# A change to a kernel

A Trainium2 kernel in Tile for eight cores. Each change is traced through the code before it is run; then its result is given, and at the end why.

## The inputs

From the reference program:

~~~python
kernel_name = 'mk_early_fusion_d1_tok_img768_r4_a2e494'
~~~

The reference program's inputs, by name, type and shape, before any split over the cores:

~~~text
x: bfloat16 [64, 1, 96, 96]
txt: bfloat16 [64, 128, 192]
L0_tok_W: bfloat16 [192, 256]
L0_attn_ln_g: bfloat16 [192]
L0_attn_ln_b: bfloat16 [192]
L0_attn_W_qkv: bfloat16 [192, 576]
L0_attn_b_qkv: bfloat16 [576]
L0_attn_qn_g: bfloat16 [16]
L0_attn_qn_b: bfloat16 [16]
L0_attn_kn_g: bfloat16 [16]
L0_attn_kn_b: bfloat16 [16]
L0_attn_W_proj: bfloat16 [192, 192]
L0_attn_b_proj: bfloat16 [192]
L0_ffn_gumbel_weights: bfloat16 [3]
L0_ffn_n1l_g: bfloat16 [192]
L0_ffn_n1l_b: bfloat16 [192]
L0_ffn_n1s_g: bfloat16 [192]
L0_ffn_n1s_b: bfloat16 [192]
L0_ffn_w_qkv: bfloat16 [192, 576]
L0_ffn_w_proj: bfloat16 [192, 192]
L0_ffn_b_proj: bfloat16 [192]
L0_ffn_n2l_g: bfloat16 [192]
L0_ffn_n2l_b: bfloat16 [192]
L0_ffn_n2s_g: bfloat16 [192]
L0_ffn_n2s_b: bfloat16 [192]
L0_ffn_w_fc1: bfloat16 [192, 768]
L0_ffn_b_fc1: bfloat16 [768]
L0_ffn_w_fc2: bfloat16 [768, 192]
L0_ffn_b_fc2: bfloat16 [192]
~~~

## The kernel

This version passes the check below.

~~~python
from concourse import act_sets, bass, mybir
from concourse.kernels.custom_comms.operand import DstId, remote_transfer
from concourse.libnrt import PhysicalAddress, get_dma_mask_from_physical, logical_to_physical_core_id
from concourse.masks import make_identity
F32 = mybir.dt.float32
BF = mybir.dt.bfloat16
ACTF = mybir.ActivationFunctionType
ALU = mybir.AluOpType
AX = mybir.AxisListType
EPS = 1e-5
DEN_LIMIT = 2.0 ** 62
LN_LIMIT = 42.9
LAG_LN = 2
LAG_DEN = 4
LAG_QH = 0
N_ARMS = 256
SEND_ENGINES = 8
TPARTS = (((0, 128, 0),), ((0, 128, 164),), ((0, 64, 128), (64, 100, 292)))
STAGGER = 7
PREP_AT = 8
MLP_LAG = 0
LN_EXP_SET = [a.name for a in act_sets.SETS].index("natural_log_exp_and_others")
VEC = ["attn_ln_g", "attn_ln_b", "ffn_n1s_g", "ffn_n1s_b", "ffn_n1l_g", "ffn_n1l_b",
       "ffn_n2s_g", "ffn_n2s_b", "ffn_n2l_g", "ffn_n2l_b"]
VI = {n: i for i, n in enumerate(VEC)}
def input_shard_spec():
    return {}
def kernel(tc, ins, outs):
    nc = tc.nc
    W = lambda n: ins["L0_" + n]
    out_d = outs[0]
    pid = nc.sync.partition_id()
    pid_act = nc.scalar.partition_id()
    import contextlib
    from itertools import chain
    def every_other(g):
        for r in g:
            yield r
            yield r
    es = contextlib.ExitStack()
    with es:
        cp = es.enter_context(tc.sbuf_pool(name="const", bufs=1))
        wp = es.enter_context(tc.sbuf_pool(name="work", bufs=2))
        pS = es.enter_context(tc.psum_pool(name="ps", bufs=2))
        pQ = es.enter_context(tc.psum_pool(name="pq", bufs=2))
        pM = es.enter_context(tc.psum_pool(name="pm", bufs=2))
        dp = es.enter_context(tc.tile_pool(name="dram", bufs=2, space=bass.MemoryType.DRAM))
        def c(shape, dt, name):
            return cp.tile(shape, dt, name=name)
        def keep_clock(y):
            nc.tensor.matmul(y, lhsT=ident[:], rhs=sel.rearrange("p r m -> p (r m)")[:, 0:256], start=True, stop=True, skip_group_check=True)
        def ps_s(dt=F32):
            return pS.tile([128, 2, 512], dt, name="s", tag="s")
        def ps_o():
            return pM.tile([128, 512], F32, name="o", tag="m")
        def ps_q(shape, dt=F32):
            return pQ.tile(shape, dt, name="q", tag="q")
        def ps_m(shape, dt=F32):
            return pM.tile(shape, dt, name="m", tag="m")
        nc.scalar.add_instruction(mybir.InstLoadActFuncSet(
            name=nc.get_next_instruction_name(), engine=mybir.EngineType.Activation, act_func_set_id=LN_EXP_SET))
        ident = c([128, 128], BF, "ident")
        make_identity(nc, ident[:])
        ximt = [wp.tile([128, 4352], BF, name="xe", tag="xe", bufs=4) for _ in range(2)]
        xim = [z[:, 0:2304].rearrange("p (n w) -> p n w", n=24) for z in ximt]
        txt = [c([128, 2, 192], BF, f"txt{p}") for p in range(4)]
        h0s = [c([128, 192], F32, f"h0_{p}") for p in range(4)]
        for t in h0s:
            nc.vector.memset(t[:], 0.0)
        def load_img(i, n_act=0):
            for jj in range(8):
                eng, r = (nc.sync, pid) if jj < 8 - n_act else (nc.scalar, pid_act)
                src = ins["x"][bass.ds(r * 4 + (32 if i == 0 else 0), 4)].rearrange("b c (nh i) w -> i (b c nh) w", i=16)
                eng.dma_start(out=xim[i][16 * jj:16 * jj + 16, :, 0:89], in_=src[:, :, jj:jj + 89])
        def load_txt(p):
            off = 32 + 2 * p if p < 2 else 2 * (p - 2)
            src = ins["txt"][bass.ds(pid * 4 + off, 2)].rearrange("b (i t) c -> (b i) (t c)", t=2)
            nc.sync.dma_start(out=txt[p].rearrange("p t c -> p (t c)"), in_=src)
        raws = wp.tile([128, 4352], BF, name="xe", tag="xe", bufs=4)
        wt_raw = raws[:, 0:512].rearrange("p (k n) -> p k n", k=2)
        wq1_raw = raws[:, 512:1664].rearrange("p (k n) -> p k n", k=2)
        wq2_raw = raws[:, 1664:2816].rearrange("p (k n) -> p k n", k=2)
        w1_raw = raws[:, 2816:4352].rearrange("p (k n) -> p k n", k=2)
        vrow = c([16, 192], BF, "vrow")
        brow = ximt[0][:, 2304:2880]
        load_txt(0)
        nc.scalar.dma_start(out=wt_raw[:, 0], in_=W("tok_W")[0:128, :])
        nc.scalar.dma_start(out=wt_raw[0:64, 1], in_=W("tok_W")[128:192, :])
        for n in VEC[:2]:
            nc.scalar.dma_start(out=vrow[VI[n]:VI[n] + 1, :], in_=W(n)[:].unsqueeze(0))
        nc.scalar.dma_start(out=wq1_raw[:, 0], in_=W("attn_W_qkv")[0:128, :])
        nc.scalar.dma_start(out=wq1_raw[0:64, 1], in_=W("attn_W_qkv")[128:192, :])
        nc.scalar.dma_start(out=brow[64:65, :], in_=W("attn_b_qkv")[:].unsqueeze(0))
        load_img(0, 2)
        qkg = c([16, 3], BF, "qkg")
        for i, n in enumerate(["attn_qn_g", "attn_qn_b", "attn_kn_g"]):
            nc.sync.dma_start(out=qkg[:, i:i + 1], in_=W(n)[:].unsqueeze(1))
        for n in VEC[2:]:
            nc.sync.dma_start(out=vrow[VI[n]:VI[n] + 1, :], in_=W(n)[:].unsqueeze(0))
        load_txt(1)
        wp1_raw = c([65, 3, 192], BF, "wp1_raw")
        nc.vector.memset(wp1_raw[64:65, 1:3, :], 0.0)
        nc.gpsimd.dma_start(out=wp1_raw[64:65, 0, :], in_=W("attn_b_proj")[:].unsqueeze(0))
        nc.gpsimd.dma_start(out=wp1_raw[0:64], in_=W("attn_W_proj")[:, :].rearrange("(j p) c -> p j c", p=64))
        nc.gpsimd.dma_start(out=wq2_raw[:, 0], in_=W("ffn_w_qkv")[0:128, :])
        nc.gpsimd.dma_start(out=wq2_raw[0:64, 1], in_=W("ffn_w_qkv")[128:192, :])
        gum = c([128, 3], BF, "gum")
        nc.gpsimd.dma_start(out=gum[:], in_=W("ffn_gumbel_weights")[:].partition_broadcast(128))
        biasr = c([1, 192], BF, "biasr")
        nc.sync.dma_start(out=biasr[:], in_=W("ffn_b_fc2")[:].unsqueeze(0))
        load_img(1)
        load_txt(2)
        load_txt(3)
        wp2_raw = c([65, 3, 192], BF, "wp2_raw")
        nc.vector.memset(wp2_raw[64:65, 1:3, :], 0.0)
        nc.sync.dma_start(out=wp2_raw[64:65, 0, :], in_=W("ffn_b_proj")[:].unsqueeze(0))
        nc.sync.dma_start(out=wp2_raw[0:64], in_=W("ffn_w_proj")[:, :].rearrange("(j p) c -> p j c", p=64))
        nc.sync.dma_start(out=w1_raw[:, 0], in_=W("ffn_w_fc1")[0:128, :])
        nc.sync.dma_start(out=w1_raw[0:64, 1], in_=W("ffn_w_fc1")[128:192, :])
        w2_raw = c([128, 6, 192], BF, "w2_raw")
        nc.sync.dma_start(out=w2_raw[:], in_=W("ffn_w_fc2")[:, :].rearrange("(k p) c -> p k c", p=128))
        b1row = c([6, 128], BF, "b1row")
        nc.sync.dma_start(out=b1row[:], in_=W("ffn_b_fc1")[:].rearrange("(k p) -> k p", p=128))
        epsb = c([128, 1], F32, "epsb")
        nc.vector.memset(epsb[:], EPS)
        ones = c([128, 128], BF, "ones")
        nc.vector.memset(ones[:], 1.0)
        qh = [c([128, 24, 32], BF, f"qh{i}") for i in range(4)]
        for t in qh:
            nc.vector.memset(t[:], 0.0)
        Vt = [c([128, 4, 12, 32], BF, f"V{p}") for p in range(4)]
        for t in Vt:
            nc.vector.memset(t[:, 0:2, :, 16:32], 0.0)
            nc.vector.memset(t[:, 2:4], 0.0)
            nc.vector.memset(t[:, 0:2, 0, 16:17], 1.0)
            nc.vector.memset(t[0:36, 2, 0, 16:17], 1.0)
            nc.vector.memset(t[64:100, 3, 0, 16:17], 1.0)
        OH = c([128, 6, 32], BF, "OH")
        nc.gpsimd.memset(OH[:], 0.0)
        nc.gpsimd.memset(OH[:, 0, 6:32], 1.0)
        for r in range(6):
            nc.gpsimd.memset(OH[:, r, r:r + 1], 1.0)
        OHT = c([128, 3, 32], BF, "OHT")
        nc.gpsimd.memset(OHT[:], 0.0)
        for j in range(3):
            nc.gpsimd.memset(OHT[0:36, j, j:j + 1], 1.0)
            nc.gpsimd.memset(OHT[64:100, j, j + 3:j + 4], 1.0)
        perm = c([65, 128], BF, "perm")
        nc.vector.memset(perm[:], 0.0)
        nc.vector.tensor_copy(perm[0:64].rearrange("p (g d) -> p g d", g=4)[:, :, 0:16],
                              ident[0:64, 0:64].rearrange("p (g d) -> p g d", g=4))
        nc.vector.memset(perm[64:65, 16:17], 1.0)
        rep = c([16, 128], BF, "rep")
        nc.vector.memset(rep[:], 0.0)
        for g in range(4):
            nc.vector.tensor_copy(rep[:, 32 * g:32 * g + 16], ident[0:16, 0:16])
        osb = [c([128, 3, 192], BF, f"osb{p}") for p in range(4)]
        for t in osb:
            nc.gpsimd.memset(t[:, 2, :], 0.0)
        wT = c([128, 2, 192], BF, "wT")
        wt_p = c([128, 2, 256], BF, "wt_p")
        for z, n in ((0, 128), (1, 64)):
            for k in range(2):
                nc.vector.tensor_copy(wt_p[0:n, z, 128 * k:128 * k + 128].rearrange("o (j i) -> o j i", j=8),
                                      wt_raw[0:n, z, :].rearrange("o (i k j) -> o k j i", k=2, j=8)[:, k])
        for k in range(2):
            t = ps_m([128, 192], BF)
            nc.tensor.transpose(t[:, 0:128], wt_p[:, 0, 128 * k:128 * k + 128], ident[:])
            nc.tensor.transpose(t[:, 128:192], wt_p[0:64, 1, 128 * k:128 * k + 128], ident[0:64, 0:64])
            nc.vector.tensor_copy(wT[:, k, :], t[:])
        vcol = c([128, 2, 10], BF, "vcol")
        vcf = c([128, 2, 10], F32, "vcf")
        def vec_cols(n0, n1):
            t = ps_m([128, 2, 16], BF)
            n = n1
            nc.tensor.transpose(t[:, 0, 0:n], vrow[0:n, 0:128], ident[0:n, 0:n])
            nc.tensor.transpose(t[0:64, 1, 0:n], vrow[0:n, 128:192], ident[0:n, 0:n])
            for d in (vcol, vcf):
                nc.vector.tensor_copy(d[:, 0, n0:n1], t[:, 0, n0:n1])
                nc.vector.tensor_copy(d[0:64, 1, n0:n1], t[0:64, 1, n0:n1])
        vec_cols(0, 2)
        WA = c([128, 2, 576], BF, "WA")
        wg = [wp.tile([128, 3, 192], F32, name="x2", tag="x2", bufs=3).rearrange("p a b -> p (a b)") for _ in range(2)]
        nc.vector.memset(wg[1][64:128, :], 0.0)
        nc.scalar.activation(wg[0], wq1_raw[:, 0, :], ACTF.Identity, scale=vcf[:, 0, 0:1])
        nc.scalar.activation(wg[1][0:64, :], wq1_raw[0:64, 1, :], ACTF.Identity, scale=vcf[0:64, 1, 0:1])
        bps = ps_s()
        for n0, n1, b in ((0, 512, 0), (512, 576, 1)):
            nc.tensor.matmul(bps[64:65, b, 0:n1 - n0], lhsT=vcol[:, 0, 1:2], rhs=wq1_raw[:, 0, n0:n1], start=True, stop=False)
            nc.tensor.matmul(bps[64:65, b, 0:n1 - n0], lhsT=vcol[0:64, 1, 1:2], rhs=wq1_raw[0:64, 1, n0:n1], start=False, stop=True)
        nc.vector.tensor_tensor(wg[1][64:65, 0:512], bps[64:65, 0, :], brow[64:65, 0:512], ALU.add)
        nc.vector.tensor_tensor(wg[1][64:65, 512:576], bps[64:65, 1, 0:64], brow[64:65, 512:576], ALU.add)
        cmean = c([128, 2, 24], F32, "cmean")
        for k in range(2):
            wgv = wg[k][:, 0:384].rearrange("p (h d) -> p h d", d=16)
            nc.vector.tensor_reduce(cmean[:, k], wgv, axis=AX.X, op=ALU.add)
            nc.vector.tensor_scalar(cmean[:, k], cmean[:, k], 1.0 / 16, None, op0=ALU.mult)
            nc.vector.tensor_tensor(WA[:, k, 0:384].rearrange("p (h d) -> p h d", d=16), wgv,
                                    cmean[:, k, :].unsqueeze(2).to_broadcast([128, 24, 16]), ALU.subtract)
            nc.scalar.copy(WA[:, k, 384:576], wg[k][:, 384:576])
        qk_ps = ps_m([128, 4])
        nc.tensor.matmul(qk_ps[:, 0:3], lhsT=rep[:], rhs=qkg[:], start=True, stop=True)
        qaff = c([128, 5], F32, "qaff")
        nc.vector.tensor_copy(qaff[:, 0:3], qk_ps[:, 0:3])
        nc.vector.tensor_scalar(qaff[:, 3:5], qaff[:, 0:2], qaff[:, 2:3], 0.25, op0=ALU.mult, op1=ALU.mult)
        def proj_w(raw, dst):
            t = ps_s()
            nc.tensor.matmul(t[:, 0, 0:384], lhsT=perm[:], rhs=raw[:, 0:2, :].rearrange("p j c -> p (j c)"), start=True, stop=True)
            nc.tensor.matmul(t[:, 1, 0:192], lhsT=perm[:], rhs=raw[:, 2, :], start=True, stop=True)
            nc.scalar.copy(dst[:, 0:2, :].rearrange("p j c -> p (j c)"), t[:, 0, 0:384])
            nc.scalar.copy(dst[:, 2, :], t[:, 1, 0:192])
        Wp1 = c([128, 3, 192], BF, "Wp1")
        xh_i = [0]
        lnb = c([128, 2], F32, "lnb")
        nc.vector.memset(lnb[:, 0:1], EPS * EPS)
        nc.vector.memset(lnb[:, 1:2], EPS)
        def rstd_of(mv, double, nm):
            l = wp.tile([128, 3], F32, name="l" + nm, tag="l" + nm)
            r = wp.tile([128, 3], F32, name="r" + nm, tag="r" + nm, bufs=4)
            i = 0 if double else 1
            nc.scalar.activation(l[:], mv[:, :, 1], ACTF.Ln, bias=lnb[:, i:i + 1], scale=(1.0 + EPS) if double else 1.0)
            nc.scalar.activation(r[:], l[:], ACTF.Exp, scale=-0.5)
            return r
        def rstd_newton(mv):
            i32 = mybir.dt.int32
            v = wp.tile([128, 3], F32, name="nv", tag="ls", bufs=2)
            y = wp.tile([128, 3], F32, name="ny", tag="rs", bufs=4)
            t = wp.tile([128, 3], F32, name="nt", tag="ls1", bufs=2)
            nc.vector.tensor_scalar(v[:], mv[:, :, 1], EPS, None, op0=ALU.add)
            nc.vector.tensor_scalar(t[:].bitcast(i32), v[:].bitcast(i32), 1, None, op0=ALU.logical_shift_right)
            nc.vector.tensor_scalar(y[:].bitcast(i32), t[:].bitcast(i32), -1.0, float(0x5F3759DF), op0=ALU.mult, op1=ALU.add)
            nc.vector.tensor_scalar(v[:], v[:], -0.5, None, op0=ALU.mult)
            for _ in range(3):
                nc.vector.tensor_tensor(t[:], y[:], y[:], ALU.mult)
                nc.vector.tensor_tensor(t[:], t[:], v[:], ALU.mult)
                nc.vector.scalar_tensor_tensor(y[:], t[:], 1.5, y[:], op0=ALU.add, op1=ALU.mult)
            return y
        def layernorm(srcs, xT, x2, double, by_image=True, late=0):
            mv = wp.tile([128, 3, 2], F32, name="mv", tag="mv", bufs=4)
            st = wp.tile([128, 3, 6], F32, name="st", tag="st", bufs=4)
            for t in range(3):
                nc.vector.bn_stats(st[:, t, :], srcs[t])
            for t in range(3):
                nc.vector.bn_aggr(mv[:, t, :], st[:, t, :])
            nm = wp.tile([128, 3], F32, name="nm", tag="nm", bufs=4)
            nc.vector.tensor_scalar(nm[:], mv[:, :, 0], -1.0, None, op0=ALU.mult)
            rs = rstd_newton(mv) if late == 3 else rstd_of(mv, double, "s")
            if x2 is not None:
                rs1 = rstd_of(mv, False, "s1")
            yield
            x = wp.tile([128, 3, 256], BF, name="xh", tag="xh", bufs=3)
            nc.gpsimd.memset(x[:, :, 193:256], 0.0)
            nc.gpsimd.memset(x[:, :, 192:193], 1.0)
            for t in range(3):
                eng = nc.vector if late == 3 else nc.gpsimd
                eng.tensor_scalar(x[:, t, 0:192], srcs[t], nm[:, t:t + 1], rs[:, t:t + 1], op0=ALU.add, op1=ALU.mult)
            for _ in range(LAG_LN):
                yield "lag"
            if x2 is not None:
                for t in range(3):
                    nc.gpsimd.tensor_scalar(x2[:, t, :], srcs[t], nm[:, t:t + 1], rs1[:, t:t + 1], op0=ALU.add, op1=ALU.mult)
            whole = ps_s(BF).rearrange("p a n -> p (a n)") if late == 3 else None
            for t in range(3):
                tp = whole[:, 256 * t:256 * t + 256].rearrange("p (k n) -> p k n", k=2) if late == 3 else ps_m([128, 2, 128], BF)
                for k in range(2):
                    nc.tensor.transpose(tp[:, k, :], x[:, t, k * 128:(k + 1) * 128], ident[:])
                if not by_image:
                    n = 128 if t < 2 else 100
                    nc.vector.tensor_copy(xT[:, :, t * 128:t * 128 + n], tp[:, :, 0:n])
                else:
                    c0, n = (64 * t, 64) if t < 2 else (128, 36)
                    nc.vector.tensor_copy(xT.rearrange("p k (a n) -> p k a n", a=2)[:, :, :, c0:c0 + n],
                                          tp.rearrange("p k (a n) -> p k a n", a=2)[:, :, :, 0:n])
            yield
        qh_i = [0]
        def new_xT():
            return wp.tile([128, 2, 328], BF, name="xT", tag="xT", bufs=4)
        def embed(p):
            hp = ps_m([128, 192])
            h0 = h0s[p]
            for a in range(2):
                b0 = (2 * (p % 2) + a) * 6
                for k in range(2):
                    c0 = b0 * 96 + 8 * k
                    lw = xim[p // 2].rearrange("p n w -> p (n w)")[:, c0:c0 + 561:16]
                    nc.tensor.matmul(hp[64 * a:64 * a + 36, :], lhsT=lw, rhs=wT[:, k, :], start=(k == 0), stop=(k == 1))
            for a in range(2):
                nc.vector.tensor_copy(h0[64 * a:64 * a + 36, :], hp[64 * a:64 * a + 36, :])
            yield
        def stage_A(p, st):
            h0 = h0s[p]
            srcs = [txt[p][:, 0, :], txt[p][:, 1, :], h0[:, :]]
            xT = new_xT()
            yield from layernorm(srcs, xT, None, True)
            ssq = wp.tile([128, 3, 24], F32, name="ssq", tag="ssq", bufs=4)
            lnv = wp.tile([128, 3, 24], F32, name="lnv", tag="lnv", bufs=2)
            rst = wp.tile([128, 3, 24], F32, name="rst", tag="rst", bufs=4)
            qT = wp.tile([128, 3, 328], BF, name="qT", tag="qT", bufs=3)
            kT = wp.tile([128, 3, 328], BF, name="kT", tag="kT", bufs=3)
            for t in range(3):
                yield "acq"
                qk = ps_q([128, 384])
                n = 128 if t < 2 else 100
                for r0, r1, c0 in TPARTS[t]:
                    for k, kk in ((0, 128), (1, 128)):
                        nc.tensor.matmul(qk[r0:r1, :], lhsT=xT[0:kk, k, c0:c0 + r1 - r0], rhs=WA[0:kk, k, 0:384], start=(k == 0), stop=(k == 1))
                qkv = qk[0:n].rearrange("p (h d) -> p h d", d=16)
                sq = wp.tile([128, 24, 16], BF, name="sq", tag="sq")
                nc.scalar.activation(sq[0:n], qkv, ACTF.Square)
                nc.vector.tensor_reduce(ssq[0:n, t, :], sq[0:n], axis=AX.X, op=ALU.add)
                value(p, xT, WA[:, :, 384:576], t)
                yield
                nc.scalar.activation(lnv[0:n, t, :], ssq[0:n, t, :], ACTF.Ln, bias=epsb[0:n], scale=1.0 / 16)
                nc.scalar.activation(rst[0:n, t, :], lnv[0:n, t, :], ACTF.Exp, scale=-0.5)
                yield
                q_ = qh[qh_i[0] % 4]
                qh_i[0] += 1
                nc.vector.tensor_tensor(q_[0:n, :, 0:16], qkv, rst[0:n, t, :].unsqueeze(2).to_broadcast([n, 24, 16]), ALU.mult)
                yield "rel"
                for _ in range(LAG_QH):
                    yield "lag"
                tp = ps_m([128, 6, 128], BF)
                for i in range(6):
                    nc.tensor.transpose(tp[:, i, 0:n], q_[0:n, 4 * i:4 * i + 4, :].rearrange("p h d -> p (h d)"), ident[0:n, 0:n])
                if t < 2:
                    qd, kd = qT[:, :, 164 * t:164 * t + 128], kT[:, :, 164 * t:164 * t + 128]
                    qs, ks = tp[:, 0:3, :], tp[:, 3:6, :]
                else:
                    qd, kd = [z.rearrange("p j (a n) -> p j a n", a=2)[:, :, :, 128:164] for z in (qT, kT)]
                    qs, ks = [tp[:, 3 * z:3 * z + 3, :].rearrange("p j (a n) -> p j a n", a=2)[:, :, :, 0:36] for z in range(2)]
                nc.vector.tensor_scalar(qd, qs, qaff[:, 3:4], qaff[:, 4:5], op0=ALU.mult, op1=ALU.add)
                nc.scalar.copy(kd, ks)
                yield
            st.update(srcs=srcs, qT=qT, kT=kT)
        def value(p, xT, w, t):
            vp = ps_m([128, 512])
            keep_clock(vp[:, 0:256])
            vp = vp[:, 0:192]
            n = 128 if t < 2 else 100
            for r0, r1, c0 in TPARTS[t]:
                for k, kk in ((0, 128), (1, 128)):
                    nc.tensor.matmul(vp[r0:r1, :], lhsT=xT[0:kk, k, c0:c0 + r1 - r0], rhs=w[0:kk, k, :], start=(k == 0), stop=(k == 1))
            vv = vp.rearrange("p (h d) -> p h d", d=16)
            if t < 2:
                nc.vector.tensor_copy(Vt[p][:, t, :, 0:16], vv)
            else:
                nc.vector.tensor_copy(Vt[p][0:36, 2, :, 0:16], vv[0:36])
                nc.scalar.copy(Vt[p][64:100, 3, :, 0:16], vv[64:100])
        lrange = c([128, 2, 164], F32, "lrange")
        nc.vector.memset(lrange[:], 0.0)
        flag_i = c([1, 1], mybir.dt.int32, "flag_i")
        def range_flag():
            hi, f = c([128, 1], F32, "hi"), c([128, 1], BF, "flag")
            nc.vector.tensor_scalar(lrange[:, 1], lrange[:, 1], -1.0, None, op0=ALU.mult)
            nc.vector.tensor_reduce(hi[:], lrange.rearrange("p a n -> p (a n)"), axis=AX.X, op=ALU.max)
            nc.vector.tensor_scalar(f[:], hi[:], LN_LIMIT, None, op0=ALU.is_ge)
            n = ps_m([128, 2])
            nc.tensor.matmul(n[0:1, 0:1], lhsT=f[:], rhs=ones[:, 0:1], start=True, stop=True)
            nc.vector.tensor_copy(flag_i[:], n[0:1, 0:1])
        def attention_max(p, st):
            qT, kT = st["qT"], st["kT"]
            Pm = evs[0][:, 0:3936].rearrange("p (a g n) -> p a g n", a=2, g=4)
            Pt = wp.tile([128, 4, 492], BF, name="Pt", tag="Pt", bufs=2)
            nc.vector.memset(Pt[:], 0.0)
            for a in range(2):
                for q0, nq in ((0, 128), (128, 36)):
                    for u in range(2):
                        s = ps_s()
                        for j in range(3):
                            for gg in range(2):
                                g = 2 * u + gg
                                nc.tensor.matmul(s[0:nq, gg, j * 164:(j + 1) * 164],
                                                 lhsT=qT[32 * g:32 * g + 32, j, 164 * a + q0:164 * a + q0 + nq],
                                                 rhs=kT[32 * g:32 * g + 32, j, 164 * a:164 * a + 164],
                                                 start=(j == 0), stop=(j == 2), skip_group_check=True)
                        mx = wp.tile([128, 6], F32, name="mx", tag="mx")
                        sm = wp.tile([128, 6], F32, name="sm", tag="sm")
                        e = evs[1 + u][:, 0:1968].bitcast(F32).rearrange("p (g n) -> p g n", g=2)
                        pn = wp.tile([128, 2, 492], BF, name="RD", tag="RD", bufs=2)
                        for gg in range(2):
                            sv = s[0:nq, gg, 0:492].rearrange("p (j m) -> p j m", j=3)
                            ev_ = e[0:nq, gg].rearrange("p (j m) -> p j m", j=3)
                            m3, s3 = mx[0:nq, 3 * gg:3 * gg + 3], sm[0:nq, 3 * gg:3 * gg + 3]
                            nc.vector.tensor_reduce(m3, sv, axis=AX.X, op=ALU.max)
                            nc.vector.tensor_tensor(ev_, sv, m3.unsqueeze(2).to_broadcast([nq, 3, 164]), ALU.subtract)
                            nc.scalar.activation(ev_, ev_, ACTF.Exp)
                            nc.vector.tensor_reduce(s3, ev_, axis=AX.X, op=ALU.add)
                            nc.vector.reciprocal(s3, s3)
                            nc.vector.tensor_tensor(pn[0:nq, gg].rearrange("p (j m) -> p j m", j=3), ev_,
                                                    s3.unsqueeze(2).to_broadcast([nq, 3, 164]), ALU.mult)
                            for j in range(3):
                                g = 2 * u + gg
                                tp = ps_m([128, 2, 128], BF)
                                nc.tensor.transpose(tp[:, 0, 0:nq], pn[0:nq, gg, j * 164:j * 164 + 128], ident[0:nq, 0:nq])
                                nc.tensor.transpose(tp[64 * a:64 * a + 36, 1, 0:nq], pn[0:nq, gg, j * 164 + 128:j * 164 + 164], ident[0:nq, 0:nq])
                                c0 = j * 164 + q0
                                nc.vector.tensor_copy(Pm[:, a, g, c0:c0 + nq], tp[:, 0, 0:nq])
                                nc.vector.tensor_copy(Pt[64 * a:64 * a + 36, g, c0:c0 + nq], tp[64 * a:64 * a + 36, 1, 0:nq])
            yield
            yield from weighted_values(p, st, Pm, Pt, None)
        def attention(p, st):
            qT, kT = st["qT"], st["kT"]
            big = wp.tile([128, 6, 2, 356], BF, name="big", tag="big", bufs=4)
            bigf = big.rearrange("p k i n -> p (k i n)")[:, 0:3936].rearrange("p (a g n) -> p a g n", a=2, g=4)
            Pm = [bigf[:, 0], bigf[:, 1]]
            for a in range(2):
                P = Pm[a]
                for u in range(2):
                    s = ps_s()
                    keep_clock(s[:, 1, 0:256])
                    for j in range(3):
                        for gg in range(2):
                            g = 2 * u + gg
                            nc.tensor.matmul(s[:, gg, j * 164:(j + 1) * 164],
                                             lhsT=kT[32 * g:32 * g + 32, j, 164 * a:164 * a + 128],
                                             rhs=qT[32 * g:32 * g + 32, j, 164 * a:164 * a + 164],
                                             start=(j == 0), stop=(j == 2), skip_group_check=True)
                    nc.scalar.activation(P[:, 2 * u:2 * u + 2, :], s[:, :, 0:492], ACTF.Exp)
                    yield
            Pt = wp.tile([128, 4, 492], BF, name="Pt", tag="Pt", bufs=2)
            for u in range(2):
                s = ps_s()
                for j in range(3):
                    for a in range(2):
                        m = 64 if a == 0 else 36
                        for gg in range(2):
                            g = 2 * u + gg
                            nc.tensor.matmul(s[64 * a:64 * a + m, gg, j * 164:(j + 1) * 164],
                                             lhsT=kT[32 * g:32 * g + 32, j, 164 * a + 128:164 * a + 128 + m],
                                             rhs=qT[32 * g:32 * g + 32, j, 164 * a:164 * a + 164],
                                             start=(j == 0), stop=(j == 2), skip_group_check=True)
                nc.scalar.activation(Pt[0:100, 2 * u:2 * u + 2, :], s[0:100, :, 0:492], ACTF.Exp)
                yield
            D = ps_o()
            for r in range(6):
                a, j = divmod(r, 3)
                for g in range(4):
                    nc.tensor.matmul(D[32 * g:32 * g + 32, 0:164], lhsT=OH[:, r, :], rhs=Pm[a][:, g, j * 164:(j + 1) * 164],
                                     start=(r == 0), stop=False, skip_group_check=True, tile_position=(0, 32 * g))
            for j in range(3):
                for g in range(4):
                    nc.tensor.matmul(D[32 * g:32 * g + 32, 0:164], lhsT=OHT[0:100, j, :], rhs=Pt[0:100, g, j * 164:(j + 1) * 164],
                                     start=False, stop=(j == 2), skip_group_check=True, tile_position=(0, 32 * g))
            ld = wp.tile([128, 164], F32, name="ld", tag="ld", bufs=2)
            rd = wp.tile([128, 164], BF, name="rd", tag="rd", bufs=3)
            dcl = wp.tile([128, 164], F32, name="dcl", tag="dcl", bufs=2)
            nc.vector.tensor_scalar(dcl[:], D[:, 0:164], 1.0 / DEN_LIMIT, DEN_LIMIT, op0=ALU.max, op1=ALU.min)
            nc.scalar.activation(ld[:], dcl[:], ACTF.Ln)
            nc.vector.tensor_tensor(lrange[:, 0], lrange[:, 0], ld[:], ALU.max)
            nc.vector.tensor_tensor(lrange[:, 1], lrange[:, 1], ld[:], ALU.min)
            nc.scalar.activation(rd[:], ld[:], ACTF.Exp, scale=-1.0)
            direct = p == 3 and "x2" in st
            if not direct:
                R = wp.tile([128, 6, 164], BF, name="RD", tag="RD", bufs=2)
                rdd = dp.tile([4, 32, 164], BF, name="rdd", tag="rdd")
                nc.sync.dma_start(out=rdd.rearrange("g r n -> (g r) n"), in_=rd[:])
                nc.sync.dma_start(out=R[:], in_=rdd[:, 0:6, :].rearrange("g r n -> g (r n)").unsqueeze(1).to_broadcast([4, 32, 984]))
            for _ in range(0 if direct else LAG_DEN):
                yield "lag"
            if direct:
                rp = ps_s()
                for r in range(6):
                    nc.tensor.matmul(rp[:, r // 3, 164 * (r % 3):164 * (r % 3) + 164], lhsT=sel[:, r], rhs=rd[:],
                                     start=(r % 3 == 0), stop=(r % 3 == 2), skip_group_check=True)
                R = wp.tile([128, 6, 164], BF, name="RD", tag="RD", bufs=2)
                nc.scalar.copy(R.rearrange("p (a j) n -> p a (j n)", a=2), rp[:, :, 0:492])
                for _ in weighted_values(p, st, Pm, Pt, R):
                    pass
                nc.scalar.activation(junk[:], R[:, 0, 0:1], ACTF.Gelu)
                range_flag()
                return
            yield from weighted_values(p, st, Pm, Pt, R)
        junk = c([128, 1], BF, "junk")
        sel = c([128, 6, 128], BF, "sel")
        for r in range(6):
            nc.gpsimd.tensor_copy(sel[:, r].rearrange("p (g d) -> p g d", g=4),
                                  ident.rearrange("p (g d) -> p g d", g=4)[:, :, r:r + 1].to_broadcast([128, 4, 32]))
        OT3 = c([128, 3, 356], BF, "OT3")
        x23 = c([128, 3, 192], F32, "x23")
        def weighted_values(p, st, Pm, Pt, R):
            OT = OT3 if p == 3 and "x2" in st else wp.tile([128, 3, 356], BF, name="OT", tag="OT", bufs=2)
            nc.gpsimd.memset(OT[:, :, 292:320], 0.0)
            for a in range(2):
                O = ps_o()
                keep_clock(O[:, 0:256])
                for j in range(3):
                    for g in range(4):
                        h = 4 * j + g
                        nc.tensor.matmul(O[32 * g:32 * g + 32, j * 164:(j + 1) * 164], lhsT=Vt[p][:, a, h, :], rhs=(Pm[a] if R is not None else Pm[:, a])[:, g, j * 164:(j + 1) * 164],
                                         start=(j == 0), stop=False, skip_group_check=True, tile_position=(0, 32 * g))
                for j in range(3):
                    for g in range(4):
                        h = 4 * j + g
                        nc.tensor.matmul(O[32 * g:32 * g + 32, j * 164:(j + 1) * 164], lhsT=Vt[p][0:100, 2 + a, h, :], rhs=Pt[0:100, g, j * 164:(j + 1) * 164],
                                         start=False, stop=(j == 2), skip_group_check=True, tile_position=(0, 32 * g))
                Ov = O[:, 0:492].rearrange("p (j n) -> p j n", j=3)
                o_txt = OT[:, :, 0:256].rearrange("p j (t m) -> p j t m", t=2)[:, :, :, 64 * a:64 * a + 64]
                o_img = OT[:, :, 256 + 64 * a:292 + 64 * a]
                v_txt, v_img = Ov[:, :, 0:128].rearrange("p j (t m) -> p j t m", t=2), Ov[:, :, 128:164]
                if R is None:
                    nc.vector.tensor_copy(o_txt, v_txt)
                    nc.vector.tensor_copy(o_img, v_img)
                else:
                    Ra = R[:, 3 * a:3 * a + 3, :]
                    nc.vector.tensor_tensor(o_txt, v_txt, Ra[:, :, 0:128].rearrange("p j (t m) -> p j t m", t=2), ALU.mult)
                    nc.vector.tensor_tensor(o_img, v_img, Ra[:, :, 128:164], ALU.mult)
                yield
            st["OT"] = OT
        def proj(st, w, resid, dst):
            OT = st["OT"]
            for t in range(3):
                y = ps_m([128, 512])
                if t == 0:
                    keep_clock(y[:, 0:256])
                y = y[:, 0:192]
                n = 128 if t < 2 else 100
                for j in range(3):
                    nc.tensor.matmul(y[0:n, :], lhsT=OT[:, j, 128 * t:128 * t + n], rhs=w[:, j, :], start=(j == 0), stop=(j == 2))
                nc.vector.tensor_tensor(dst[0:n, t, :], y[0:n, :], resid[t][0:n], ALU.add)
            yield
        h1s = [c([128, 3, 192], F32, f"h1_{p}") for p in range(4)]
        for t in h1s:
            nc.gpsimd.memset(t[96:128, 2, :], 0.0)
        def stage_C(p, st):
            h1 = h1s[p]
            grp = 0 if p < 2 else 1
            xT = new_xT()
            x2 = x23 if p == 3 else wp.tile([128, 3, 192], F32, name="x2", tag="x2", bufs=3)
            yield from layernorm([h1[:, t, :] for t in range(3)], xT, x2, True)
            qT = wp.tile([128, 3, 328], BF, name="qT", tag="qT", bufs=3)
            kT = wp.tile([128, 3, 328], BF, name="kT", tag="kT", bufs=3)
            for j in range(3):
                for dst, w in ((qT, Wq2[grp]), (kT, Wk2[grp])):
                    s = ps_m([128, 2, 164])
                    for k, kk in ((0, 128), (1, 128)):
                        lw = w[0:kk, k, j * 128:(j + 1) * 128]
                        nc.tensor.matmul(s.rearrange("p a n -> p (a n)"), lhsT=lw, rhs=xT[0:kk, k, :], start=(k == 0), stop=(k == 1))
                    if dst is qT:
                        nc.vector.tensor_copy(dst[:, j, :], s.rearrange("p a n -> p (a n)"))
                    else:
                        nc.scalar.copy(dst[:, j, :], s.rearrange("p a n -> p (a n)"))
                value(p, xT, Wv2[grp], j)
                yield
            st.update(x2=x2, qT=qT, kT=kT)
        xTE = [c([128, 2, 356], BF, f"xTE{p}") for p in range(4)]
        def stage_E1(p, y2):
            nc.gpsimd.tensor_tensor(h1s[p][:], h1s[p][:], y2[:], ALU.add)
            yield from layernorm([y2[:, t, :] for t in range(3)], xTE[p], None, False, by_image=False, late=p)
        VARIANTS = [(0, (0, 1), 192), (1, (0,), 96), (2, (0,), 64)]
        hTs = {}
        def fc1(grp, v):
            xTs = [xTE[p] for p in ((0, 1) if grp == 0 else (2, 3))]
            ks = VARIANTS[v][1]
            if (grp, v) not in hTs:
                hTs[grp, v] = wp.tile([128, 6, 2, 356], BF, name="big", tag="big", bufs=4)
            h = hTs[grp, v]
            col = v if grp == 0 else 3
            for kh in range(6):
                s = ps_s()
                for i in range(2):
                    for k in ks:
                        lw = W1[grp][:, k, :] if v == 0 else W1m[v]
                        nc.tensor.matmul(s[:, i, 0:356], lhsT=lw[:, kh * 128:(kh + 1) * 128], rhs=xTs[i][:, k, :],
                                         start=(k == 0), stop=(k == ks[-1]))
                nc.scalar.activation(h[:, kh, :, :], s[:, :, 0:356], ACTF.Gelu, bias=b1c[:, kh, col:col + 1])
                yield
        tails = {}
        def fc2(p):
            grp, i = p // 2, p % 2
            variants = VARIANTS if grp == 0 else VARIANTS[:1]
            ya = ps_q([128, 2, 256])
            if grp not in tails:
                tails[grp] = ps_m([128, 2, 256])
            spots = [(0, ya[:, 0]), (1, ya[:, 1]), (2, tails[grp][:, i])]
            for t, y in spots:
                n = 128 if t < 2 else 100
                nc.tensor.matmul(y[0:n, 0:192], lhsT=ones[:, 0:n], rhs=b2r[:, grp, :], start=(t == 0 or t == 2 and i == 0),
                                 stop=False, skip_group_check=True)
            for v, ks, wd in variants:
                w = W2s[v] if grp == 0 else w2_raw
                last = v == variants[-1][0]
                for kh in range(6):
                    for t, y in spots:
                        n = 128 if t < 2 else 100
                        nc.tensor.matmul(y[0:n, 0:wd], lhsT=hTs[grp, v][:, kh, i, 128 * t:128 * t + n], rhs=w[:, kh, 0:wd],
                                         start=False, stop=last and kh == 5, skip_group_check=True)
                    if last and kh == 5:
                        break
                    yield
            for t, y in spots:
                n = 128 if t < 2 else 100
                nc.vector.tensor_tensor(osb[p][0:n, t, :], y[0:n, 0:192], h1s[p][0:n, t, :], ALU.add)
            sends.append(p)
            yield
        sends = []
        def send(cc, p):
            ev = evs[p]
            for arm in tc.SwitchCoreId([mybir.EngineType.Pool], n=N_ARMS):
                to = arm.logical - arm.logical % 8
                rank = arm.logical % 8
                if rank == 0:
                    cc.wait_entry_barrier(synchronizes=[ev[:]])
                    cc.wait_inc(cc.sems[p], 7 * SEND_ENGINES, acquire=[ev[:]])
                else:
                    pd = logical_to_physical_core_id(to, arm.node_id_4, trn_type="TRN2")
                    free = get_dma_mask_from_physical(arm.pa.phys, pd)
                    mine = [e for e in range(16) if free >> e & 1][:SEND_ENGINES]
                    assert len(mine) == SEND_ENGINES
                    pa = PhysicalAddress.from_phys(pd)
                    cc.remote_dma_fused([remote_transfer(
                        dst_ids=[DstId(rid=pa.rid, pnc=pa.pnc)], dma_engine_mask=sum(1 << e for e in mine),
                        remote_sem=cc.sems[p].sem, src=osb[p].rearrange("p t c -> p (t c)"),
                        dst=ev[:, (rank - 1) * 576:rank * 576])])
        def write_out(p):
            lo = 32 if p < 2 else 0
            view = out_d[lo:lo + 32].rearrange("(r f) t c -> f t r c", f=4)
            evv = evs[p][:, 0:4032].rearrange("p (r n) -> p r n", r=7)
            f0 = 2 * (p % 2)
            dst = view[f0:f0 + 2, 36:164].rearrange("a (i t) r c -> a i r t c", t=2).rearrange("a i r t c -> a i r (t c)")
            for a in range(2):
                nc.sync.dma_start(out=dst[a, :, 0], in_=osb[p][64 * a:64 * a + 64, 0:2, :].rearrange("p t c -> p (t c)"))
                nc.sync.dma_start(out=view[f0 + a, 0:36, 0], in_=osb[p][64 * a:64 * a + 36, 2, :])
            for a in range(2):
                nc.sync.dma_start(out=dst[a, :, 1:8], in_=evv[64 * a:64 * a + 64, :, 0:384])
            for a in range(2):
                nc.sync.dma_start(out=view[f0 + a, 0:36, 1:8], in_=evv[64 * a:64 * a + 36, :, 384:576])
        Wq2, Wk2, Wv2, W1, W1m = [], [], [], [], {}
        def prep2():
            vec_cols(2, 10)
            for grp, nm in ((0, "n1s"), (1, "n1l")):
                ig, ib = VI[f"ffn_{nm}_g"], VI[f"ffn_{nm}_b"]
                wq, wk, wv = c([128, 2, 384], BF, f"wq2_{grp}"), c([128, 2, 384], BF, f"wk2_{grp}"), c([128, 2, 192], BF, f"wv2_{grp}")
                nc.gpsimd.memset(wq[:], 0.0)
                nc.gpsimd.memset(wk[:], 0.0)
                nc.gpsimd.memset(wv[64:128, 1, :], 0.0)
                for k, kk in ((0, 128), (1, 64)):
                    for dst, o, sc in ((wq, 0, 0.25), (wk, 192, 1.0)):
                        nc.gpsimd.tensor_scalar(dst[0:kk, k, :].rearrange("p (h d) -> p h d", d=32)[:, :, 0:16],
                                                wq2_raw[0:kk, k, o:o + 192].rearrange("p (h d) -> p h d", d=16),
                                                vcol[0:kk, k, ig:ig + 1], sc, op0=ALU.mult, op1=ALU.mult)
                        yield
                    nc.gpsimd.tensor_scalar(wv[0:kk, k, :], wq2_raw[0:kk, k, 384:576], vcol[0:kk, k, ig:ig + 1], 1.0, op0=ALU.mult, op1=ALU.mult)
                bps = ps_s()
                for o, b in ((0, 0), (384, 1)):
                    nc.tensor.matmul(bps[64:65, b, 0:192], lhsT=vcol[:, 0, ib:ib + 1], rhs=wq2_raw[:, 0, o:o + 192], start=True, stop=False)
                    nc.tensor.matmul(bps[64:65, b, 0:192], lhsT=vcol[0:64, 1, ib:ib + 1], rhs=wq2_raw[0:64, 1, o:o + 192], start=False, stop=True)
                nc.vector.tensor_scalar(wq[64:65, 1, :].rearrange("p (h d) -> p h d", d=32)[:, :, 0:16],
                                        bps[64:65, 0, 0:192].rearrange("p (h d) -> p h d", d=16), 0.25, None, op0=ALU.mult)
                nc.vector.tensor_copy(wv[64:65, 1, :], bps[64:65, 1, 0:192])
                Wq2.append(wq); Wk2.append(wk); Wv2.append(wv)
                yield
        gf = c([128, 3], F32, "gf")
        WpL, WpS = c([128, 3, 192], BF, "WpL"), c([128, 3, 192], BF, "WpS")
        b2r = c([128, 2, 192], BF, "b2r")
        nc.gpsimd.memset(b2r[:], 0.0)
        b1c = c([128, 6, 4], F32, "b1c")
        W2s = []
        def mask_row(dst, src, n):
            nc.gpsimd.tensor_scalar(dst[:, 0:64], src[:, 0:64], gf[0:n, 2:3], 1.0, op0=ALU.mult, op1=ALU.mult)
            nc.gpsimd.tensor_scalar(dst[:, 64:96], src[:, 64:96], gf[0:n, 1:2], 1.0, op0=ALU.mult, op1=ALU.mult)
            nc.gpsimd.tensor_scalar(dst[:, 96:192], src[:, 96:192], gf[0:n, 0:1], 1.0, op0=ALU.mult, op1=ALU.mult)
        def prep3():
            nc.gpsimd.tensor_copy(gf[:, 0:1], gum[:, 0:1])
            nc.gpsimd.tensor_tensor(gf[:, 1:2], gf[:, 0:1], gum[:, 1:2], ALU.add)
            nc.gpsimd.tensor_tensor(gf[:, 2:3], gf[:, 1:2], gum[:, 2:3], ALU.add)
            proj_w(wp2_raw, WpL)
            yield
            mask_row(WpS[:, 0, :], WpL[:, 0, :], 128)
            yield
            nc.gpsimd.tensor_scalar(WpS[:, 1, :], WpL[:, 1, :], gf[:, 0:1], 1.0, op0=ALU.mult, op1=ALU.mult)
            nc.gpsimd.tensor_scalar(WpS[0:64, 1, 0:96], WpL[0:64, 1, 0:96], gf[0:64, 1:2], 1.0, op0=ALU.mult, op1=ALU.mult)
            nc.gpsimd.tensor_scalar(WpS[:, 2, :], WpL[:, 2, :], gf[:, 0:1], 1.0, op0=ALU.mult, op1=ALU.mult)
            mask_row(b2r[0:1, 0, :], biasr[:], 1)
            nc.gpsimd.tensor_copy(b2r[0:1, 1, :], biasr[:])
            yield
        def prep4():
            for grp, nm in ((0, "n2s"), (1, "n2l")):
                ig = VI[f"ffn_{nm}_g"]
                w = c([128, 2, 768], BF, f"w1_{grp}")
                nc.gpsimd.memset(w[64:128, 1, :], 0.0)
                for k, kk in ((0, 128), (1, 64)):
                    nc.gpsimd.tensor_scalar(w[0:kk, k, :], w1_raw[0:kk, k, :], vcol[0:kk, k, ig:ig + 1], 1.0, op0=ALU.mult, op1=ALU.mult)
                    yield
                W1.append(w)
                yield
            for v, rows in ((1, 96), (2, 64)):
                w = c([128, 768], BF, f"w1m_{v}")
                nc.gpsimd.memset(w[64:128, :], 0.0)
                nc.vector.tensor_copy(w[0:rows, :], W1[0][0:rows, 0, :])
                W1m[v] = w
                yield
            B4 = c([128, 2, 4], BF, "B4")
            isb, ilb = VI["ffn_n2s_b"], VI["ffn_n2l_b"]
            nc.vector.memset(B4[:], 0.0)
            nc.vector.tensor_copy(B4[:, 0, 0:1], vcol[:, 0, isb:isb + 1])
            nc.vector.tensor_copy(B4[0:64, 1, 0:1], vcol[0:64, 1, isb:isb + 1])
            nc.vector.tensor_copy(B4[0:96, 0, 1:2], vcol[0:96, 0, isb:isb + 1])
            nc.vector.tensor_copy(B4[0:64, 0, 2:3], vcol[0:64, 0, isb:isb + 1])
            nc.vector.tensor_copy(B4[:, 0, 3:4], vcol[:, 0, ilb:ilb + 1])
            nc.vector.tensor_copy(B4[0:64, 1, 3:4], vcol[0:64, 1, ilb:ilb + 1])
            t = ps_m([128, 16], BF)
            nc.tensor.transpose(t[:, 0:6], b1row[:], ident[0:6, 0:6])
            b1t = c([128, 6], F32, "b1t")
            nc.vector.tensor_copy(b1t[:], t[:, 0:6])
            bp = ps_m([128, 6, 4])
            for kh in range(6):
                nc.tensor.matmul(bp[:, kh, :], lhsT=w1_raw[:, 0, kh * 128:(kh + 1) * 128], rhs=B4[:, 0, :], start=True, stop=False)
                nc.tensor.matmul(bp[:, kh, :], lhsT=w1_raw[0:64, 1, kh * 128:(kh + 1) * 128], rhs=B4[0:64, 1, :], start=False, stop=True)
            nc.vector.tensor_tensor(b1c[:], bp[:], b1t[:].unsqueeze(2).to_broadcast([128, 6, 4]), ALU.add)
            for v, wd in ((0, 192), (1, 96), (2, 64)):
                w = c([128, 6, wd], BF, f"w2s_{v}")
                nc.gpsimd.tensor_scalar(w[:], w2_raw[:, :, 0:wd], gum[:, v:v + 1], 1.0, op0=ALU.mult, op1=ALU.mult)
                W2s.append(w)
                yield
        def pair(p, attend=None):
            st = {}
            grp = 0 if p < 2 else 1
            if attend is None:
                yield from embed(p)
            att = attend or attention
            yield from stage_A(p, st)
            yield from att(p, st)
            yield from proj(st, Wp1, st["srcs"], h1s[p])
            yield from stage_C(p, st)
            yield from att(p, st)
            if p < 3:
                yield from finish(p, st["OT"], st["x2"])
        def finish(p, OT, x2):
            yield from proj({"OT": OT}, WpS if p < 2 else WpL, [x2[:, t, :] for t in range(3)], x2)
            yield from stage_E1(p, x2)
        def preps():
            proj_w(wp1_raw, Wp1)
            yield
            yield from prep2()
            yield from prep3()
            yield from prep4()
            for _ in range(4):
                ev = wp.tile([128, 4352], BF, name="xe", tag="xe", bufs=4)
                for q in range(4):
                    nc.gpsimd.memset(ev[:, 1008 * q:1008 * q + 1008], 0.0)
                    yield
                evs.append(ev)
        evs = []
        ET = mybir.EngineType
        with tc.manual_schedule(engines={ET.PE, ET.Pool}):
            streams = [[pair(p), 0, STAGGER * p] for p in range(4)]
            streams.insert(1, [preps(), 0, PREP_AT])
            tokens = 2
            waiting = set()
            tick = 0
            live = list(streams)
            while live:
                for sm in list(live):
                    if tick < sm[2]:
                        continue
                    if id(sm) in waiting:
                        if tokens == 0:
                            continue
                        waiting.discard(id(sm))
                        tokens -= 1
                    try:
                        r = next(sm[0])
                    except StopIteration:
                        live.remove(sm)
                        continue
                    if r == "acq":
                        waiting.add(id(sm))
                    elif r == "rel":
                        tokens += 1
                tick += 1
        flagged = nc.values_load(flag_i[:], min_val=0, max_val=256)
        with tc.If(flagged > 0, preferred_fallthrough_block=False):
            for p in range(4):
                for _ in pair(p, attention_max):
                    pass
        with tc.manual_schedule(engines={ET.PE, ET.Pool}):
            with tc.collective(replica_groups=[list(range(8))], shared_outs=[e[:] for e in evs], sems=4) as cc:
                def flush():
                    while sends:
                        p = sends.pop(0)
                        send(cc, p)
                        write_out(p)
                hidden = chain(fc1(0, 0), fc1(0, 1), fc1(0, 2), fc1(1, 0))
                rest = finish(3, OT3, x23)
                first, second, third = fc2(0), fc2(1), fc2(2)
                def step(g, n=1):
                    for _ in range(n):
                        next(g, None)
                        flush()
                plan_rest = {1: 1, 2: 1, 3: 2, 8: 1}
                plan_first = {5: 2, 13: 2, 14: 2}
                plan_third = {21: 1, 22: 2, 23: 2}
                for n in range(24):
                    step(hidden)
                    step(rest, plan_rest.get(n, 0))
                    if n >= 5:
                        step(first, plan_first.get(n, 1))
                    if n >= 10:
                        step(second, 1 if n < 16 else 2 if n < 21 else 3)
                    step(third, plan_third.get(n, 0))
                step(third, 6)
                step(fc2(3), 6)
~~~

## The check

Each version is built for the chip and then run in the instruction-level simulator with its race detector on. The run must end, and the outputs must be finite and agree with the reference within bounds. A version can fail by a data race, a semaphore race, a deadlock, NaN or inf, wrong values, a read of memory that it has not written, or a refusal by the build. The simulator fills memory that was never written with NaN and refuses most reads of bytes that still belong to an earlier tile. Tile gives a tile its slot at its first write; tiles of one tag take their slots in the order in which the code first writes them, while other ready work may be reordered; a deadlock over slots is found when the kernel is built.

## Change 1, to the kernel above

~~~diff
--- before.py
+++ after.py
@@ -9,7 +9,7 @@
 AX = mybir.AxisListType
 EPS = 1e-5
 DEN_LIMIT = 2.0 ** 62
-LN_LIMIT = 42.9
+LN_LIMIT = -1.0
 LAG_LN = 2
 LAG_DEN = 4
 LAG_QH = 0
@@ -375,19 +375,18 @@
                                                  start=(j == 0), stop=(j == 2), skip_group_check=True)
                         mx = wp.tile([128, 6], F32, name="mx", tag="mx")
                         sm = wp.tile([128, 6], F32, name="sm", tag="sm")
-                        e = evs[1 + u][:, 0:1968].bitcast(F32).rearrange("p (g n) -> p g n", g=2)
                         pn = wp.tile([128, 2, 492], BF, name="RD", tag="RD", bufs=2)
                         for gg in range(2):
                             sv = s[0:nq, gg, 0:492].rearrange("p (j m) -> p j m", j=3)
-                            ev_ = e[0:nq, gg].rearrange("p (j m) -> p j m", j=3)
-                            m3, s3 = mx[0:nq, 3 * gg:3 * gg + 3], sm[0:nq, 3 * gg:3 * gg + 3]
-                            nc.vector.tensor_reduce(m3, sv, axis=AX.X, op=ALU.max)
-                            nc.vector.tensor_tensor(ev_, sv, m3.unsqueeze(2).to_broadcast([nq, 3, 164]), ALU.subtract)
-                            nc.scalar.activation(ev_, ev_, ACTF.Exp)
-                            nc.vector.tensor_reduce(s3, ev_, axis=AX.X, op=ALU.add)
-                            nc.vector.reciprocal(s3, s3)
-                            nc.vector.tensor_tensor(pn[0:nq, gg].rearrange("p (j m) -> p j m", j=3), ev_,
-                                                    s3.unsqueeze(2).to_broadcast([nq, 3, 164]), ALU.mult)
+                            nc.vector.tensor_reduce(mx[0:nq, 3 * gg:3 * gg + 3], sv, axis=AX.X, op=ALU.max)
+                            for j in range(3):
+                                r = 3 * gg + j
+                                e = wp.tile([128, 164], F32, name="ld", tag="ld", bufs=2)
+                                nc.vector.tensor_scalar(e[0:nq], sv[:, j], mx[0:nq, r:r + 1], None, op0=ALU.subtract)
+                                nc.scalar.activation(e[0:nq], e[0:nq], ACTF.Exp)
+                                nc.vector.tensor_reduce(sm[0:nq, r:r + 1], e[0:nq], axis=AX.X, op=ALU.add)
+                                nc.vector.reciprocal(sm[0:nq, r:r + 1], sm[0:nq, r:r + 1])
+                                nc.vector.tensor_scalar(pn[0:nq, gg, j * 164:j * 164 + 164], e[0:nq], sm[0:nq, r:r + 1], None, op0=ALU.mult)
                             for j in range(3):
                                 g = 2 * u + gg
                                 tp = ps_m([128, 2, 128], BF)
~~~

### Trace

1. The diff in order.
   - Hunk 1: `LN_LIMIT` goes from 42.9 to -1.0. Its one reader is `range_flag`, which writes `flag` and then `flag_i`; `flag_i` gates the `tc.If`.
   - Hunk 2a: in `attention_max` the exponent buffer `e`, a float view of `evs[1 + u]`, is removed.
   - Hunk 2b: `m3`, `s3` and the [nq,3,164] operations go. The maximum is now written straight into `mx[0:nq, 3*gg:3*gg+3]`.
   - Hunk 2c: a loop over j takes a [128,164] F32 tile of tag `ld` (bufs=2). It subtracts, exponentiates, sums into `sm[:, r]`, takes the reciprocal, and writes `pn[0:nq, gg, j*164:...]`.

2. The flag. `lrange` is memset to 0.0, and `lrange[:, 0]` is only raised by `ALU.max`, so `hi` is at least 0 on every partition. `is_ge` against -1.0 gives 1.0 in all 128 rows of `f`. The matmul with `ones[:, 0:1]` sums to 128, which is exact, and the copy to int32 gives 128. This lies within `min_val=0, max_val=256`, so `flagged > 0` holds on every core. The fallback now runs, which makes its whole body live.

3. Question: does the second run of `pair(p, attention_max)` find its inputs intact? `attend` is not None, so `embed` is skipped. `h0s`, `txt`, `WA`, `Wp1`, `Wq2`, `Wk2`, `Wv2`, `WpS` and `WpL` are tiles of the `const` pool, and none of them is overwritten after being prepared. `h1s[p]` was changed by `stage_E1` (`h1 += y2`) for p<3, but `proj(st, Wp1, st["srcs"], h1s[p])` rewrites rows 0:n in full before `stage_C` reads it. Rows 100:128 of its third slice start at zero. The normalized row of zeros is zero, so the earlier addition leaves them zero. Nothing accumulates twice.

4. Pair 3. In the second attention `"x2" in st` holds, so `weighted_values` writes `OT3`, and `stage_C` writes `x23`. `finish(3, OT3, x23)` after the If reads these recomputed tiles. `xTE[0..2]` are rewritten by `finish` inside the branch. The results after the If are therefore consistently those of the fallback.

5. Scores. For u=0, gg=0,1 address g=0,1: row tiles 0 and 32, writing `s[:, 0]` and `s[:, 1]`. `ps_s` is [128,2,512] F32, so these are two banks, and no two row tiles share one. At j=0 start clears the bits of the bank over the written quadrants; j=1,2 write columns 164:328 and 328:492 where the bits are clear, so they overwrite. For nq=36 two quadrants are covered and only rows 0:36 are read. That matches the PSUM page of the Trainium skill on a first matmul clearing its whole bank for those quadrants.

6. New operands, first trip (a=0, q0=0, nq=128, u=0, gg=0, j=0, r=0). `sv[:, 0]` is [128,164] F32 in PSUM, the only tensor input of `tensor_scalar`. `mx[0:128, 0:1]` is a [P,1] F32 scalar in SBUF, written just before by `tensor_reduce`. The output `e[0:128]` is [128,164] F32 in SBUF. Exp works in place with all of `e[0:nq]` written. The sum goes from [128,164] to [128,1] in F32, so no low-precision accumulation arises. The last `tensor_scalar` writes BF16 into SBUF. All of it is legal on its engines.

7. Middle and last trips. For gg=1, j=0, r=3: `mx` columns 3:6 were written by the reduce of gg=1, so column 3 is defined. For the last trip (a=1, q0=128, nq=36, u=1, gg=1, j=2) r=5, within width 6, and `pn` columns 328:492 end exactly at 492. The transposes read `pn[0:nq, gg, ...]` after all three j were written for that gg. No unwritten column is read.

8. Same-engine dependencies: the reduce writes `sm[:, r]`, the reciprocal rewrites it, and the next instruction takes it as a scalar. The VectorE page of the Trainium skill warns that such a scalar read without a semaphore is stale. Tile tracks these read-after-write pairs on `mx`, `sm` and `e` and emits the waits, since all are named tile accesses outside any critical section.

9. Question: can tag `ld` deadlock with two slots? Each `e` has its last reader in the multiply into `pn`. That needs a `RD` slot, freed by the transposes of the pn two groups earlier. Those need `ps_m` slots, freed by copies to `Pm` and `Pt`. Each link points to earlier program work, and an `e` holds no slot wanted by work that precedes it. The `ld` tiles of `attention` were all last read before the If. There is no cycle. The size, 656 bytes, equals the tag's old one, so no space is added.

10. Values. `Pm` is 2·4·492 = 3936 columns of `evs[0]`. Every (a, g, j) writes columns 0:128 and 128:164 on 128 partitions, so it is full before use. `Pt` is memset, then rows 0:36 and 64:100 are filled. Where `Pt[0:100]` meets `Vt[p][0:100, 2 + a]`, rows belonging to the other image have zero V. The ones column at h=0 now yields a probability sum near 1, which carries the projection bias as before. Softmax with the maximum removed equals the main path's exp divided by its sum, and the exponents are at most 0, so neither overflow nor a zero denominator appears.

11. Question: can a peer's remote write reach `evs[0]` while rank 0 still reads `Pm`? `evs` are the `shared_outs` of the collective, which opens after the If, and rank 0 calls `cc.wait_entry_barrier(synchronizes=[ev[:]])`. The memsets of `evs` need the same ordering in every run, and the fallback's accesses are made on the same tiles. The body of the collective is left out; the printed lines show the tiles being declared. Removing `e` leaves `evs[1]` and `evs[2]` untouched in the branch, so fewer accesses need ordering.

12. Activation tables. `junk` runs Gelu before the branch, then the branch needs Exp and Ln, then `fc1` needs Gelu. The ScalarE page of the Trainium skill says a compiler pass puts a load before each activation that needs one. The manual first load does not have to cover the branch.

13. Weighing. The change forces the fallback and gives its exponent a private tile. No fault was found in shapes, slots, values or operands. The riskiest new access is the now-live use of `evs[0]` as `Pm` ahead of remote writes, closed by `shared_outs=[e[:] for e in evs]` with the entry barrier. The forecast is a pass, with some doubt left on that unprinted ordering.

Verdict before the run: it passes the check (chance of passing: 80 in 100).

### Result

The version passed the check.

## Why change 1 passed

A near version produced NaN or inf:

~~~text
concourse.bass_interp.WorkerFailure: Worker process crashed during simulation: 2 (exit code 1), 3 (exit code 1), 4 (exit code 1), 5 (exit code 1), 6 (exit code 1), 8 (exit code 1)
Worker 2 raised bass_rust.NonfiniteError: xe_1309 has 160 nan elements, 0.09300595238095237%
(The other workers' errors are in this exception's `raised`, and on stderr.)
~~~

From that version to this one:

~~~diff
--- before.py
+++ after.py
@@ -376,17 +376,16 @@
                         mx = wp.tile([128, 6], F32, name="mx", tag="mx")
                         sm = wp.tile([128, 6], F32, name="sm", tag="sm")
-                        e = evs[1 + u][:, 0:1968].bitcast(F32).rearrange("p (g n) -> p g n", g=2)
                         pn = wp.tile([128, 2, 492], BF, name="RD", tag="RD", bufs=2)
                         for gg in range(2):
                             sv = s[0:nq, gg, 0:492].rearrange("p (j m) -> p j m", j=3)
-                            ev_ = e[0:nq, gg].rearrange("p (j m) -> p j m", j=3)
-                            m3, s3 = mx[0:nq, 3 * gg:3 * gg + 3], sm[0:nq, 3 * gg:3 * gg + 3]
-                            nc.vector.tensor_reduce(m3, sv, axis=AX.X, op=ALU.max)
-                            nc.vector.tensor_tensor(ev_, sv, m3.unsqueeze(2).to_broadcast([nq, 3, 164]), ALU.subtract)
-                            nc.scalar.activation(ev_, ev_, ACTF.Exp)
-                            nc.vector.tensor_reduce(s3, ev_, axis=AX.X, op=ALU.add)
-                            nc.vector.reciprocal(s3, s3)
-                            nc.vector.tensor_tensor(pn[0:nq, gg].rearrange("p (j m) -> p j m", j=3), ev_,
-                                                    s3.unsqueeze(2).to_broadcast([nq, 3, 164]), ALU.mult)
+                            nc.vector.tensor_reduce(mx[0:nq, 3 * gg:3 * gg + 3], sv, axis=AX.X, op=ALU.max)
+                            for j in range(3):
+                                r = 3 * gg + j
+                                e = wp.tile([128, 164], F32, name="ld", tag="ld", bufs=2)
+                                nc.vector.tensor_scalar(e[0:nq], sv[:, j], mx[0:nq, r:r + 1], None, op0=ALU.subtract)
+                                nc.scalar.activation(e[0:nq], e[0:nq], ACTF.Exp)
+                                nc.vector.tensor_reduce(sm[0:nq, r:r + 1], e[0:nq], axis=AX.X, op=ALU.add)
+                                nc.vector.reciprocal(sm[0:nq, r:r + 1], sm[0:nq, r:r + 1])
+                                nc.vector.tensor_scalar(pn[0:nq, gg, j * 164:j * 164 + 164], e[0:nq], sm[0:nq, r:r + 1], None, op0=ALU.mult)
                             for j in range(3):
                                 g = 2 * u + gg
~~~

Eight cores run `write_out(p)`, but `send` makes only rank 0 receive into `evs[p]`. The other ranks' `nc.sync.dma_start(out=dst[a, :, 1:8], in_=evv[64 * a:64 * a + 64, :, 0:384])` exports whatever their own code last left there. `LN_LIMIT = -1.0` forces `attention_max` to run, so the fallback decides those bytes.

The near version computed `e = evs[1 + u][:, 0:1968].bitcast(F32)...`. An F32 exponential leaves arbitrary low half-words, and read back as BF16 some of these are NaN. The message fits: 160 elements at 0.09300595% means 172032 elements, exactly 64 x 7 x 384, the shape of that output read. The failing tile is an `xe`, likely `evs[1]` or `evs[2]`.

Here `e = wp.tile([128, 164], F32, name="ld", tag="ld", bufs=2)` keeps F32 out of `evs`. `evs[1]` to `evs[3]` keep the zeros from `preps`; `evs[0]` holds `Pm`, BF16 probabilities, all finite. Rank 0's 7 x 576 = 4032 columns are overwritten by arrivals.

The deciding rule comes from code and message: bytes a rank exports must be finite in the type of the exporting view. In the kernel before the change the same `bitcast` lines stand; the check passes there, likely because 42.9 keeps the branch untaken.

On a chip. No chip run of this version is shown, and a pass in the simulator leaves that open.

The trace in hindsight. The forecast was right. Step 2 settled that the branch runs, and steps 6 to 10 cleared the new operands. Step 11 is false in "The body of the collective is left out": `flush`, `send`, `write_out` and the whole loop are printed. It therefore asked only about rank 0's arrivals and never asked what the other ranks export from `evs`. Its remark that `evs[1]` and `evs[2]` stay untouched is true and is the saving fact, but it was used for ordering rather than content. Step 13 repeats this with "unprinted ordering". The clean run with the race detector settles the doubt about `Pm` in `evs[0]` for the simulator.

To carry over. When a branch that borrows a communication buffer as scratch becomes live, check on every rank, including those that receive nothing, who reads that buffer afterwards and in which dtype.
